# A change to a kernel

A Trainium2 kernel in raw Bass. Each change is traced through the code before it is run; then its result is given, and at the end why.

## The inputs

From the reference program:

~~~python
kernel_name = 'mk_adaln_attn_ffn_d1_seqx_r4_589c89'
~~~

The reference program's inputs, by name, type and shape:

~~~text
x: float32 [8, 512, 256]
fside_16xSxS_0: float32 [16, 512, 512]
cond_64: float32 [8, 64]
mask_BxS_bk0: bool [8, 512]
L0_cond_g_in: float32 [256]
L0_cond_null_attn_bias: float32 [16]
L0_cond_Wq: float32 [256, 1024]
L0_cond_Wkv: float32 [256, 128]
L0_cond_Wo: float32 [1024, 256]
L0_cond_g_out: float32 [256]
L0_attn_Wq: float32 [256, 256]
L0_attn_bq: float32 [256]
L0_attn_Wdown: float32 [256, 64]
L0_attn_bdown: float32 [64]
L0_attn_Wup: float32 [64, 512]
L0_attn_bup: float32 [512]
L0_attn_Wout: float32 [256, 256]
L0_attn_bout: float32 [256]
L0_cond2_wt: float32 [8, 256]
L0_cond2_wg: float32 [8, 64]
L0_cond2_w_gate: float32 [8, 256, 128]
L0_cond2_w_up: float32 [8, 256, 128]
L0_cond2_w_down: float32 [8, 128, 256]
L0_cond2_sw_gate: float32 [256, 256]
L0_cond2_sw_up: float32 [256, 256]
L0_cond2_sw_down: float32 [256, 256]
L0_ffn_in_proj_w: float32 [768, 256]
L0_ffn_in_proj_b: float32 [768]
L0_ffn_out_proj_w: float32 [256, 256]
L0_ffn_out_proj_b: float32 [256]
L0_ffn_ln1_g: float32 [256]
L0_ffn_ln1_b: float32 [256]
L0_ffn_ln2_g: float32 [256]
L0_ffn_ln2_b: float32 [256]
L0_ffn_w_group: float32 [256, 4]
L0_ffn_b_group: float32 [4]
L0_ffn_w_expert: float32 [4, 256, 2]
L0_ffn_b_expert: float32 [4, 2]
L0_ffn_w1: float32 [8, 256, 512]
L0_ffn_b1: float32 [8, 512]
L0_ffn_w2: float32 [8, 512, 256]
L0_ffn_b2: float32 [8, 256]
~~~

## The kernel

This version passes the check below. Parts that the changes do not touch are left out, as marked.

~~~python
from contextlib import ExitStack
import numpy as np
import concourse.bass as bass
from concourse import mybir
F32 = mybir.dt.float32
F32R = mybir.dt.float32r
I32 = mybir.dt.int32
U8 = mybir.dt.uint8
BF16 = mybir.dt.bfloat16
ALU = mybir.AluOpType
ACT = mybir.ActivationFunctionType
AX = mybir.AxisListType.X
P = 128
NB = 8
S = 512
# ... lines 16 to 19 left out
NN = NB * NT
# ... lines 21 to 26 left out
E8, M = 8, 128
NS_E = 2 * NN + E8
CAP = NN * P
F = 512
NS_H = NN + E8 - 1
ROW = D + 2
class Dry:
# ... lines 34 to 38 left out
    def value_load(self, *a, **k):
        return 0
# ... lines 41 to 44 left out
        self.idle, self.over, self.count, self.landed = {True: [], False: []}, set(), {}, []
# ... lines 46 to 55 left out
    def did(self, name, *key):
        step = 16 if name[:2] in ("d_", "i_") else 1
        if not self.real:
            if name not in self.sem:
                self.begin(name)
            assert name not in self.over, name
            i = self.sem[name][0]
            self.count[i] += step
            assert key not in self.value[name], (name, key)
            self.value[name][key] = self.count[i]
        return self.sem[name][1], step
# ... lines 67 to 76 left out
    def wait_ge(self, *conds):
        if not self.c.real:
            return
        want = {}
        flat = list(conds)
        while flat:
            x = flat.pop(0)
            if isinstance(x, list):
                flat = x + flat
            elif x is not None:
                i, sem = self.c.sem[x[0]]
                v = self.c.value[x[0]][x[1:]]
                if v > max(self.seen.get(i, 0), want.get(i, (0, 0))[0]):
                    want[i] = (v, sem)
        for i, (v, sem) in want.items():
            self.e.wait_ge(sem, v)
            self.seen[i] = v
class Cell:
    def __init__(self, ap, *over):
        self.ap, self.over = ap, list(over)
# ... lines 97 to 104 left out
        if key not in self.taken:
# ... lines 106 to 112 left out
class Arena:
    def __init__(self, nc, start, end):
        self.nc, self.start, self.pos, self.end = nc, start, start, end
    def __call__(self, name, shape, dt=F32):
        size = int(np.prod(shape[1:])) * mybir.dt.size(dt)
        at = (self.pos + 31) // 32 * 32
        self.pos = at + size
        assert self.pos <= self.end, (name, self.pos, self.end)
        return self.nc.alloc_sbuf_tensor_at(name, list(shape), dt, offset=at)
class Spaces:
    def __init__(self, *arenas):
        self.arenas = arenas
    def __call__(self, name, shape, dt=F32):
        size = int(np.prod(shape[1:])) * mybir.dt.size(dt)
        for a in self.arenas:
            if (a.pos + 31) // 32 * 32 + size <= a.end:
                return a(name, shape, dt)
        raise AssertionError((name, size, [a.end - a.pos for a in self.arenas]))
def at(name, *key):
    return (name, *key)
# ... lines 133 to 181 left out
    yield [("kv2", b, t)]
def head_middle(b, t):
    for u in range(4):
        yield [("hs", b, t, u)]
    yield [("hs_soft", b, t)]
    yield [("hs_sum", b, t)]
    for u in range(4):
        yield [("hv", b, t, u)]
    yield [("hv_end", b, t)]
def head_back(b, t):
    yield [("turn_o", b, t)]
    yield []
    yield [("x1", b, t)]
def head_steps(b):
    yield [("turn_h", b, 0)]
    yield [("turn_h", b, 1)]
    yield [("lat", b)]
    for i in range(NT + 3):
        parts = []
        if i >= 3:
            parts.append((head_back(b, i - 3), 3))
        if i < NT:
            parts.append((head_front(b, i), 2))
        if 1 <= i <= NT:
            parts.append((head_middle(b, i - 1), 11))
        yield from weave(*parts)
def last_heads():
    b = NB - 1
    start = [[("turn_h", b, 0)], [("turn_h", b, 1)], [("lat", b)]]
    start += [x for t in range(2) for x in head_front(b, t)]
    one = list(weave((head_middle(b, 0), 11), (head_middle(b, 1), 11), (head_front(b, 2), 2))) + list(head_front(b, 3))
    two = list(weave((head_middle(b, 2), 11), (head_middle(b, 3), 11), (head_back(b, 0), 3), (head_back(b, 1), 3)))
# ... lines 214 to 220 stand in the diff
    half = H // 2
    last = NB * half
    def step(m):
        new, old, done = m < last, 1 <= m <= last, 2 <= m <= last + 1
        n, o, d = [(x // half, x % half) for x in (m, m - 1, m - 2)]
        score = lambda t: [("score", *n, t)] if new else []
        soft = lambda t: [("soft", *n, t)] if new else []
        turn = lambda *lots: [("turn_p", o[0], 2 * o[1] + j, lot) for j, lot in lots] if old else []
        x = [("values", *d)] if done else []
        yield x + ([("causal", m)] if m < half else []) + score(0) + ([("divide", *d)] if done else [])
        yield turn((0, 0), (0, 1)) + ([("nulls", *n)] if new else []) + soft(0)
        yield ([("normal", *o)] if old else []) + ([("queries", (m + 1) // half, (m + 1) % half)] if m + 1 < last else [])
        yield score(1)
        yield turn((0, 2), (1, 0)) + soft(1) + ([("spread", *o)] if old else [])
        x = [("project", *d)] if done else []
        end = done and d[1] == half - 1
        yield x + ([("pn_turn", d[0])] if end else [])
        yield score(2)
        yield turn((1, 1), (1, 2)) + soft(2) + ([("null", d[0], 0)] if end else [])
        yield [("null", d[0], 1), ("norm_o", d[0], 0)] if end else []
        yield score(3) + ([("norm_o", d[0], 1)] if end else [])
        yield [("turn_r", *o)] if old else []
        yield soft(3)
    side, hd = [], None
    for m in range(last + 2):
        if m >= half and m - half < CLEARS:
            out.append(("clear", m - half))
        if m == FOLD_AT:
            out.append(("fold_value",))
        if m % half == 1 and m // half + 1 < NB:
            side.append([pre_steps(m // half + 1), 0.18, 0.0])
        if m >= half + 2 and (m - 2) % half == 0:
# ... lines 253 to 265 left out
def setup_one(k, nc, ins):
    k.split = (k.hi - 160000) // 32 * 32
    sb, top = Arena(nc, k.base, k.split), Arena(nc, k.split, k.hi)
# ... lines 269 to 317 left out
    k.zh = top("zh", [P, ROW])
# ... lines 319 to 323 left out
        cell.over = [at("wn1", 0), at("wn1", 1)]
# ... lines 325 to 339 left out
    ins, did = k.ins, k.c.did
# ... lines 341 to 355 left out
    ins, did = k.ins, k.c.did
    nvc = ins["cond"][1:2, :].rearrange("a d -> d a")
    def once(name, dst, src):
        sp.dma_start(dst, src).then_inc(*did("d_" + name, 0))
    load_bias(k, sp, 1)
    once("wo", cols(k.wo), ins["cond_wo"].rearrange("(c p) n -> p c n", p=P))
    load_bias(k, sp, 2)
    for j in range(2):
        sp.dma_start(k.nv[DH * j:DH * j + DH, :], nvc).then_inc(*did("d_nv", j))
    for g in range(3, 8):
        load_bias(k, sp, g)
    once("gout", cols(k.gout), ins["g_out"])
    once("awq", cols(k.awq), ins["attn_wq"].rearrange("(c p) n -> p c n", p=P))
    once("bq", cols(k.bq), row(ins["attn_bq"]))
    once("wd", cols(k.wd), ins["attn_wdown"].rearrange("(c p) n -> p c n", p=P))
    once("bdn", cols(k.bd), ins["attn_bdown"].rearrange("(n o) -> n o", o=1))
    sp.dma_start(k.wup[0:DH, :], ins["attn_wup"]).then_inc(*did("d_wup", 0))
    sp.dma_start(k.wup[DH:DH + 1, :], ins["attn_bup"].rearrange("(o n) -> o n", o=1)).then_inc(*did("d_wup", 1))
    once("wout", cols(k.wout), ins["attn_wout"].rearrange("(c p) n -> p c n", p=P))
    once("bout", cols(k.bout), row(ins["attn_bout"]))
def sync_one_steps(k, sp, w, order):
    ins, did = k.ins, k.c.did
    xv = ins["x"].rearrange("b (t p) d -> b p t d", p=P)
    for step, *key in order:
        if step == "keys":
            b = key[0]
            m8 = k.mrow.of(b)
            w.wait_ge(m8.room)
            sp.dma_start(m8.ap[:, :], ins["mask"][b:b + 1, :].bitcast(U8).broadcast_to([P, S])).then_inc(*did(f"d_mrow{b % 2}", b))
            if b + 1 < NB:
                w.wait_ge(at("turn_x", b, 0), at("turn_x", b, 1))
                sp.dma_start(cols(k.xin), xv[b + 1]).then_inc(*did("d_xin", b + 1))
        elif step == "rest":
# ... lines 389 to 395 stand in the diff
            for t in range(NT):
                sp.dma_start(x1_tile(k, NB - 1, t), ins["x"][NB - 1, t * P:(t + 1) * P, :]).then_inc(*did("d_xl", t))
        elif step == "turn_o" and key[0] < NB - 1:
            b, t = key
            x = k.xr.of((b, t))
            w.wait_ge(x.room)
            sp.dma_start(x.ap[:, :], ins["x"][b, t * P:(t + 1) * P, :]).then_inc(*did(f"d_xr{t % 2}", b, t))
        elif step == "x1":
            b, t = key
            w.wait_ge(at("x1", b, t))
            sp.dma_start(k.x1d[b * NT + t], x1_tile(k, b, t)).then_inc(*did(f"d_x1_{t % 2}", b, t))
def tensor_one(k, pe, w, order):
    did, ident = k.c.did, k.ident
    for step, *key in order:
        if step == "turn_x":
            b, c = key
            m = k.rM.take(("turn_x", b, c), at("xnT", b, c))
            w.wait_ge(at("d_ident", 0), m.room)
            for t in range(NT):
                w.wait_ge(at("norm_x", b, t))
                i = pe.transpose(m.ap[:, t * P:(t + 1) * P], k.xin[:, t, c * P:(c + 1) * P], ident[:, :])
            i.then_inc(*did("turn_x", b, c))
        elif step == "keys":
            b = key[0]
            m = k.rM.take(("keys", b), at("kcp", b))
            xn = k.xnT.of(b)
            w.wait_ge(at("xnT", b, 0), at("xnT", b, 1), at("d_wk", 1), m.room)
            for c in range(2):
                i = pe.matmul(m.ap, k.wk[:, c, :, :], xn.ap[:, c, :], start=(c == 0), stop=(c == 1))
            i.then_inc(*did("kmm", b))
        elif step == "vals":
            b = key[0]
# ... lines 428 to 464 left out
                          start=False, stop=True, tile_position=(DH * j, 0)).then_inc(*did("S", b, p, t, j))
# ... lines 466 to 563 left out
def vector_one(k, dv, w, order):
    did = k.c.did
    rM, rS = k.rM, k.rS
    for step, *key in order:
# ... lines 568 to 573 left out
        elif step == "fold_key":
            w.wait_ge(at("d_wq", 0), at("d_nk", 0))
            for c in range(2):
# ... lines 577 to 580 left out
                dv.tensor_reduce(k.wvn[:, c, DH:VN], t3, AX, ALU.add).then_inc(*did("wn1", c))
# ... lines 582 to 592 left out
        elif step == "keys":
# ... lines 594 to 596 left out
            dv.tensor_scalar(mn.ap[:, :], m8.ap[:, :], 1.0, -NEG, ALU.subtract, ALU.mult).then_inc(*did("maskm", b))
        elif step == "vals":
# ... lines 599 to 605 left out
            dv.scalar_tensor_tensor(sn.ap[:, :, :], m3[:, :, DH:VN], -1.0, k.nb[:, :, :], ALU.mult, ALU.subtract).then_inc(*did("snl", b))
# ... lines 607 to 616 left out
                dv.tensor_tensor_reduce(pb.ap[:, j, SEG[t]:SEG[t] + n], rS.of(("S", b, p, t, j)).ap[:, 0:n],
                                        k.bias[:, h, CAUSAL[t]:CAUSAL[t + 1]], -1.0, sn.ap[:, t, h:h + 1], ALU.add, ALU.min,
                                        ms.ap[:, 0, j, t:t + 1]).then_inc(*did("ttr", b, p, t, j))
# ... lines 620 to 645 left out
        elif step == "norm_o":
# ... lines 647 to 651 left out
            for j in range(2):
                dv.tensor_scalar(k.hn[:, 2 * u + j, :], k.acc[u][:, j * D:(j + 1) * D], n["mv"][:, j, 0:1], n["rs"][:, j:j + 1],
                                 ALU.subtract, ALU.mult).then_inc(*did("norm_o", b, 2 * u + j))
# ... lines 655 to 665 left out
        elif step == "hs_soft":
# ... lines 667 to 671 left out
            dv.tensor_reduce(sm.ap[:, 0, :], s3, AX, ALU.max).then_inc(*did("hs_x", b, t))
            w.wait_ge(at("hs_x", b, t))
            dv.tensor_tensor(s3, s3, sm.ap[:, 0, :].unsqueeze(2).broadcast_to([P, H, H]), ALU.subtract).then_inc(*did("hs_d", b, t))
        elif step == "hs_sum":
# ... lines 676 to 678 left out
            dv.tensor_reduce(sm.ap[:, 1, :], heads(s.ap[:, :]), AX, ALU.add).then_inc(*did("hs_s", b, t))
# ... lines 680 to 693 left out
    did = k.c.did
# ... lines 695 to 712 left out
        one, two = q3[:, 4 * u:4 * u + 4, :].unsqueeze(2).broadcast_to([P, 4, H, 16]), k3.unsqueeze(1).broadcast_to([P, 4, H, 16])
# ... lines 714 to 717 left out
        one, two = s3[:, 4 * u:4 * u + 4, :].unsqueeze(2).broadcast_to([P, 4, 16, H]), v3.unsqueeze(1).broadcast_to([P, 4, 16, H])
        w.wait_ge(at("hs_e", b, t), at("kv2c", b, t, 1), pv.room)
    e.tensor_tensor(out, one, two, ALU.mult).then_inc(*k.c.did(*product_done(step, b, t, u)))
def product_sum(k, dv, w, step, b, t, u):
# ... lines 722 to 729 left out
    dv.tensor_reduce(heads(dst.ap[:, :])[:, 4 * u:4 * u + 4, :], src, AX, ALU.add).then_inc(*k.c.did(step + "_r", b, t, u))
# ... lines 731 to 735 left out
def scalar_one(k, ac, w, order):
    did = k.c.did
    rM, rS = k.rM, k.rS
    for step, *key in order:
# ... lines 740 to 750 left out
        elif step == "clear":
            i, z = key[0], k.zt[:, :].unsqueeze(1)
            w.wait_ge(at("zero", 0))
            n = CAP * E8 // CLEARS
# ... lines 755 to 837 left out
def gpsimd_one(k, po, w, order):
    did = k.c.did
    for step, *key in order:
        if step == "causal":
            g = key[0]
            w.wait_ge(at(f"d_bias{g}", NT - 1))
            for t in range(NT):
                d = k.bias[:, 2 * g:2 * g + 2, CAUSAL[t] + P * t:CAUSAL[t + 1]]
                po.affine_select(out=d, in_=d, compare_op=ALU.is_ge, fill=NEG, base=0, pattern=[[0, 2], [-1, P]],
# ... lines 847 to 878 left out
GT = GB * NT
# ... lines 880 to 886 left out
def order_tail():
    start, one, two, end = last_heads()
# ... lines 889 to 910 left out
    for part in end:
# ... lines 912 to 921 left out
def setup_two(k, nc, ins):
    sb, low = Arena(nc, k.split, k.hi), Arena(nc, k.base + 17 * 1024, k.split)
# ... lines 924 to 926 left out
    k.yd = nc.dram_tensor("y_scratch", [NN, P, D], F32).ap()
    k.yed = nc.dram_tensor("ye_scratch", [NS_E * P, D], F32).ap()
# ... lines 929 to 931 left out
    k.before = sb("ew_before", [P, E8, E8])
# ... lines 933 to 953 left out
    k.tot = sb("e_tot", [P, 4, E8])
# ... lines 955 to 974 left out
    at_ = Arena(nc, k.base, k.base + 17 * 1024)
    k.mwqk = at_("mw_wqk", [P, 2, NT * P])
    k.mwv = at_("mw_wv", [P, 2, D])
    k.mbqk = at_("mw_bqk", [P, NT + 2])
    k.mbv = at_("mw_bv", [P, D])
    k.at_mwo = at_.pos
    k.mwo = at_("mw_wo", [P, 2, D])
    k.mbo = at_("mw_bo", [P, D])
    k.mg1 = at_("mw_g1", [P, D])
    k.mb1 = at_("mw_b1", [P, D])
    k.at_mx = (at_.pos + 31) // 32 * 32
    k.mx = at_("m_x", [P, NT, D])
    k.end2 = at_.pos
# ... lines 988 to 992 left out
    did, ins = k.c.did, k.ins
# ... lines 994 to 1046 left out
def tensor_two(k, pe, w, order):
    did, ident = k.c.did, k.ident
    for step, *key in order:
# ... lines 1050 to 1115 left out
        elif step == "expert":
# ... lines 1117 to 1127 left out
            if 0 <= j - 1 < NS_E // 2:
                n = j - 1
                w.wait_ge(at("e_te1", 0))
                for u in range(2):
                    k.ereg[n, u] = pe.value_load(k.tei[0:1, 2 * n + u:2 * n + u + 1], min_val=0, max_val=E8 - 1)
# ... lines 1133 to 1155 left out
def vector_two(k, dv, w, order):
    did = k.c.did
    for step, *key in order:
# ... lines 1159 to 1167 left out
        elif step == "gate":
# ... lines 1169 to 1174 left out
            for u in range(2):
# ... lines 1176 to 1179 left out
                dv.tensor_reduce(gates[u], gv, AX, ALU.add).then_inc(*did("gate_b", g, u))
# ... lines 1181 to 1223 left out
def wide8(t, n):
    return t.unsqueeze(1).broadcast_to([P, n, E8])
def count(k, dv, w, g):
    did = k.c.did
# ... lines 1228 to 1242 left out
    dv.tensor_tensor(exc[:, :, :], inc[:, :, :], mt, ALU.subtract).then_inc(*did("c_exc", g, 0))
# ... lines 1244 to 1246 left out
    if g:
        w.wait_ge(at("c_tot", g - 1))
        dv.tensor_tensor(exc[:, :, :], exc[:, :, :], wide8(k.upto[:, g - 1, :], n), ALU.add).then_inc(*did("c_more", g))
# ... lines 1250 to 1256 left out
    dv.tensor_tensor(row[:, :, :], exc[:, :, :], wide8(k.place[:, 0:E8], n), ALU.add).then_inc(*did("c_row", g, 0))
# ... lines 1258 to 1260 left out
    dv.tensor_reduce(k.spos[:, n0:n1, :].rearrange("p t u -> p (t u)"), row[:, :, :], AX, ALU.add).then_inc(*did("c_row", g, 2))
# ... lines 1262 to 1264 left out
def slots(k, dv, w):
    did = k.c.did
    n = 2 * NN
    tot, nt, first, base = [k.tot[:, i, :] for i in range(4)]
    w.wait_ge(at("c_more", LAST))
    dv.tensor_tensor(tot, k.upto[:, LAST - 1, :], k.inc[LAST][:, 2 * NT - 1, :], ALU.add).then_inc(*did("s_tot", 0))
    w.wait_ge(at("s_tot", 0))
    dv.tensor_tensor(k.more[:, :, :], tot.unsqueeze(2).broadcast_to([P, E8, n]),
                     k.thr[:, 0:n].unsqueeze(1).broadcast_to([P, E8, n]), ALU.is_gt).then_inc(*did("s_tot", 1))
    w.wait_ge(at("s_tot", 1))
    dv.tensor_reduce(nt, k.more[:, :, :], AX, ALU.add).then_inc(*did("s_tot", 2))
    w.wait_ge(at("s_tot", 2))
    dv.tensor_tensor(k.more[:, :, 0:E8], k.before[:, :, :], wide8(nt, E8), ALU.mult).then_inc(*did("s_tot", 3))
    w.wait_ge(at("s_tot", 3))
    dv.tensor_reduce(first, k.more[:, :, 0:E8], AX, ALU.add).then_inc(*did("s_first", 0))
    w.wait_ge(at("s_first", 0))
    dv.tensor_scalar(base, first, 128.0, None, ALU.mult).then_inc(*did("s_base", 0))
    te, own, at_ = [k.tev[:, i, :] for i in range(3)]
    dv.tensor_tensor(k.isin[:, :, :], k.iota[:, 0:NS_E].unsqueeze(2).broadcast_to([P, NS_E, E8]), wide8(first, NS_E),
                     ALU.is_ge).then_inc(*did("s_in", 0))
    w.wait_ge(at("s_in", 0))
    dv.tensor_reduce(te, k.isin[:, :, :], AX, ALU.add).then_inc(*did("s_te", 0))
    w.wait_ge(at("s_te", 0))
    dv.tensor_tensor(k.isin[:, :, :], k.isin[:, :, :], wide8(first, NS_E), ALU.mult).then_inc(*did("s_in", 1))
    dv.tensor_scalar(te, te, 1.0, None, ALU.subtract).then_inc(*did("s_te", 1))
    w.wait_ge(at("s_in", 1))
    dv.tensor_reduce(own, k.isin[:, :, :], AX, ALU.max).then_inc(*did("s_own", 0))
    w.wait_ge(at("s_own", 0), at("s_te", 1))
    dv.tensor_tensor(at_, k.iota[:, 0:NS_E], own, ALU.subtract).then_inc(*did("s_own", 1))
    dv.tensor_copy(k.tei[:, :], te).then_inc(*did("e_te1", 0))
    w.wait_ge(at("s_own", 1))
    dv.tensor_scalar(at_, at_, float(NN - 1), float(P), ALU.min, ALU.mult).then_inc(*did("s_own", 2))
    w.wait_ge(at("s_own", 2))
    dv.scalar_tensor_tensor(own, te, float(CAP), at_, ALU.mult, ALU.add).then_inc(*did("s_own", 3))
    w.wait_ge(at("s_own", 3))
    dv.tensor_scalar(k.gix[:, :], own, k.place[:, E8:E8 + 1], None, ALU.add).then_inc(*did("gix", 0))
def places(k, dv, w, g):
    did = k.c.did
# ... lines 1303 to 1306 left out
    dv.tensor_tensor(row[:, :, :], k.exc[g][:, :, :], wide8(k.tot[:, 3, :], n), ALU.add).then_inc(*did("p_row", g, 0))
# ... lines 1308 to 1310 left out
    dv.tensor_reduce(k.spos[:, n0:n1, :].rearrange("p t u -> p (t u)"), row[:, :, :], AX, ALU.add).then_inc(*did("p_row", g, 2))
    w.wait_ge(at("p_row", g, 2))
    dv.tensor_copy(k.epos[:, :].rearrange("p (u t) -> p t u", u=2)[:, n0:n1, :], k.spos[:, n0:n1, :]).then_inc(*did("e_posi", g))
def route(k, dv, w, step, g):
    did = k.c.did
    n0, n1 = LOT[g]
    GT = n1 - n0
# ... lines 1318 to 1321 left out
    if step == "r_soft":
        w.wait_ge(at("e_lgc", g))
        dv.tensor_reduce(col(0), lv, AX, ALU.max).then_inc(*did("r_s", g, 0))
        w.wait_ge(at("r_s", g, 0))
        dv.tensor_tensor(lv, lv, wide(0), ALU.subtract).then_inc(*did("r_s", g, 1))
    elif step == "r_rank":
        w.wait_ge(at("r_exp", g))
        dv.tensor_reduce(col(1), lv, AX, ALU.add).then_inc(*did("r_r", g, 0))
# ... lines 1330 to 1334 left out
        own = lv.unsqueeze(3).broadcast_to([P, GT, E8, E8])
# ... lines 1336 to 1338 left out
        dv.tensor_tensor(c1, oth, own, ALU.is_equal).then_inc(*did("r_k", g, 0))
        dv.tensor_tensor(c0, oth, own, ALU.is_gt).then_inc(*did("r_k", g, 1))
    elif step == "r_cnt":
        prior = k.before[:, :, :].unsqueeze(1).broadcast_to([P, GT, E8, E8])
# ... lines 1343 to 1347 left out
        dv.tensor_reduce(gv, c0, AX, ALU.add).then_inc(*did("r_c", g, 2))
# ... lines 1349 to 1353 left out
    did = k.c.did
# ... lines 1355 to 1403 left out
def gpsimd_two(k, po, w, order):
    did = k.c.did
    for step, *key in order:
        if step == "scatter":
            n = key[0]
            w.wait_ge(at("c_pos", lot(n // NT)), at("d_ze", CLEARS - 1), at(f"d_ex1_{n // NT}", 0) if n < NN - NT else at("x1", NB - 1, NT - 1))
# ... lines 1410 to 1435 left out
def spread(b, steps):
    return [[x for at_, part in steps if at_ == SLOTS * b + s for x in part] for s in range(SLOTS)]
# ... lines 1438 to 1446 left out
def period(b):
    out = [[] for _ in range(SLOTS)]
    more = [x for y in range(1, NB) for x in prepared(y)] + [x for y in range(NB - 1) for x in finished(y)]
    more += [(SLOTS * (y - 2) + at_, part) for y in range(2, NB) for at_, part in fetch_steps(y).items()]
# ... lines 1451 to 1512 left out
def order_three():
# ... lines 1514 to 1519 left out
    out += [("h_score", NB - 1), ("h_back", NB - 1), ("h_gate", HLAST), ("h_count", HLAST)]
    return out + [("h_scatter", n) for n in range(*HLOT[HLAST])] + [("h_slots",)]
def setup_three(k, nc, ins):
# ... lines 1523 to 1532 left out
    ring = [[None] * 6 for _ in range(3)]
# ... lines 1534 to 1554 left out
    k.of = sb("m_of", [P, S])
# ... lines 1556 to 1560 left out
    end = (sb.pos + 31) // 32 * 32
# ... lines 1562 to 1572 left out
    k.x2b = [q(f"h_x2_{b}", [P, NT, ROW]) for b in range(3)] + [y(f"h_x2_{b}", [P, NT, ROW]) for b in (3, 4)]
    k.x2b += [mid(f"h_x2_{b}", [P, NT, ROW]) for b in (5, 6)] + [late("h_x2_7", [P, NT, ROW])]
    k.hxT.cells[1].ap[1] = y("h_xT11", [P, S])
    k.early = dict(q=q, w=area(k.base, k.at_mwo - k.base), x=x, mx=area(at_v + 2 * four, 2 * NT * P * 4),
                   v0=area(at_v, four), end=Arena(nc, end, k.hi))
    k.spare = [mid, late, area(at_v + four, four), Arena(nc, at_p, end), k.early["end"]]
# ... lines 1579 to 1584 left out
    did, ins = k.c.did, k.ins
# ... lines 1586 to 1622 left out
    did, ident = k.c.did, k.ident
# ... lines 1624 to 1702 left out
    did, last = k.c.did, {}
# ... lines 1704 to 1709 left out
    for p, ring in enumerate((k.qa, k.qb)):
# ... lines 1711 to 1742 left out
def vector_three(k, dv, w, order):
    did = k.c.did
    for step, *key in order:
# ... lines 1746 to 1765 left out
        elif step == "m_max":
# ... lines 1767 to 1769 left out
            dv.tensor_reduce(x.ap[:, t, 64 * half:64 * half + 64].rearrange("p (i r) -> p i r", i=2)[:, :, 2],
                             score_ring(k, b, g, t, half).of((b, g, t, half)).ap, AX, ALU.max).then_inc(*did("m_max", b, g, t, half))
# ... lines 1772 to 1791 left out
        elif step == "f_norm":
            b, t = key
            z, n = k.zb[t].of((b, t)), tile_norm(k, t)
            if b == NB - 1:
                dv.scalar_tensor_tensor(z.ap[:, :], z.ap[:, :], n["mv"][:, 0, 0:1], k.mg1[:, :], ALU.subtract, ALU.mult).then_inc(*did("m_xn", b, t))
# ... lines 1797 to 1800 left out
            dv.tensor_scalar(z.ap[:, :], z.ap[:, :], n["mv"][:, 0, 0:1], n["rs"][:, 0:1], ALU.subtract, ALU.mult).then_inc(*did("m_xn", b, t))
def scalar_three(k, ac, w, order):
    did, ins = k.c.did, k.ins
# ... lines 1804 to 1843 left out
def gpsimd_three(k, po, w, order):
    did = k.c.did
    for step, *key in order:
# ... lines 1847 to 1855 left out
        elif step == "p_qk" and key[2]:
# ... lines 1857 to 1860 left out
            po.tensor_tensor(kb.ap[:, :], z.ap[:, :], bits(qa), ALU.subtract).then_inc(*did("m_kl", b, g))
            w.wait_ge(qb.room)
            po.tensor_tensor(qb.ap[:, :], z.ap[:, :], bits(qa), ALU.subtract).then_inc(*did("m_ql", b, g))
# ... lines 1864 to 1878 left out
        elif step == "f_out":
            b, t = key
            n = tile_norm(k, t)
            w.wait_ge(at("lnm_ve", b, t))
            po.tensor_tensor(n["rs"][:, 0:1], n["ve"][:, 0:1], k.mhalf[:, 0:1], ALU.pow).then_inc(*did("lnm_rs", b, t))
        elif step == "f_norm" and key[0] < NB - 1:
            b, t = key
            z = k.zb[t].of((b, t))
            w.wait_ge(at("m_xn", b, t))
            po.tensor_tensor(z.ap[:, :], z.ap[:, :], k.mg1[:, :], ALU.mult).then_inc(*did("m_lg", b, t))
            w.wait_ge(at("m_lg", b, t))
            if b >= NB - 2:
                w.wait_ge(scored(NB - 1, 1))
            out = z.ap[:, :] if b < NB - 2 else k.x2b[b][:, t, 0:D]
            po.tensor_tensor(out, z.ap[:, :], k.mb1[:, :], ALU.add).then_inc(*did("m_lb", b, t))
HLOT = ((0, NN - 2 * NT), (NN - 2 * NT, NN - NT), (NN - NT, NN))
HLAST = len(HLOT) - 1
HX, HZ, HG = 10, 6, 4
def hlot(b):
    return max(0, b - (NB - 3))
def count_ring(k, g):
    return k.hX if g == 1 else k.hA
def order_four():
    return [("h_more",)] + [("h_expert", j) for j in range(NS_H + 4)] + [("h_end",)]
def setup_four(k, nc, ins):
    k.order4 = order_four()
    e, sb = k.early, Spaces(*k.spare)
    k.hsm = e["w"]("h_sm", [P, 13, NN, 4])
    k.hlg = e["mx"]("h_lg", [P, NN, 12])
    k.hlgT = Ring([e["x"](f"h_lgT{i}", [12, S]) for i in range(2)])
    k.cw = e["mx"]("h_cw", [P, NN, E8])
    k.hoh = e["mx"]("h_oh", [P, NN, E8])
    k.hcum = [[e["v0"](f"h_cum{g}{i}", [P, n1 - n0, E8]) for i in range(3)] for g, (n0, n1) in enumerate(HLOT)]
    k.hmore = e["v0"]("h_more", [P, E8, NN])
    k.hin = e["v0"]("h_in", [P, NS_H, E8])
    k.hin2 = e["q"]("h_in2", [P, NS_H, E8])
    k.htot = e["v0"]("h_tot", [P, HLAST + 4, E8])
    k.hte = e["v0"]("h_te", [P, 5, NS_H])
    k.hgix = e["v0"]("h_gix", [P, NS_H], I32)
    k.htei = e["v0"]("h_tei", [P, NS_H], I32)
    k.hspos = e["v0"]("h_spos", [P, NN])
    k.hsposi = e["v0"]("h_sposi", [P, NN], I32)
    k.wgx = e["end"]("hw_gx", [P, 2, 12])
    k.bgx = e["end"]("hw_bgx", [12, 1])
    k.hbefore = e["end"]("hw_before", [P, E8, E8])
    k.hupper = e["end"]("hw_upper", [P, P])
    k.hthr = e["end"]("hw_thr", [P, NN])
    k.hiota = e["end"]("hw_iota", [P, NS_H])
    k.hplace = e["end"]("hw_place", [P, E8 + 1])
    k.hones = e["end"]("h_ones", [P, P])
    k.b2 = sb("hw_b2", [P, E8 * D])
    k.g2 = sb("hw_g2", [P, D])
    k.hsT = Ring([sb(f"h_sT{i}", [P, 2, P]) for i in range(3)])
    k.hxs = Ring([sb(f"h_xs{i}", [P, ROW]) for i in range(HX)])
    k.w1 = Ring([sb(f"hw_w1{i}", [P, 2, F]) for i in range(3)])
    k.hhT = Ring([sb(f"h_hT{i}", [P, 4, P]) for i in range(2)])
    k.hz = Ring([sb(f"h_z{i}", [P, D]) for i in range(HZ)])
    k.hxg = Ring([sb(f"h_xg{i}", [P, D]) for i in range(HG)])
    k.lnh = ln_tiles(sb, "h_ln", 3)
    free = score(SLOTS * (NB - 1) + LEAD - 2)
    bank = [Cell(k.ps[:, i, :], at("m_max", *free) if i < 2 else None) for i in range(8)]
    for i in (2, 3):
        bank[i].over = [at("m_exp", NB - 1, G4 - 1, NT - 1, j) for j in range(2)]
    k.hA, k.hB = Ring(bank[0:1]), Ring(bank[1:2])
    k.hX, k.hH, k.hD = Ring(bank[0:2]), Ring([Cell(k.ps[:, i:i + 2, :], *bank[i].over) for i in (2, 4)]), Ring(bank[6:8])
    k.exch, k.inch = [None] * len(HLOT), [None] * len(HLOT)
def sync_four(k, sp, w, order):
    did, ins = k.c.did, k.ins
    def load(name, i, dst, src):
        sp.dma_start(dst, src).then_inc(*did("d_" + name, i))
    for step, *key in order:
        if step == "h_tables":
            load("gx", 0, k.wgx[:, :, 0:4], ins["w_group"].rearrange("(c p) g -> p c g", p=P))
            load("bg", 0, k.bgx[0:4, :], ins["b_group"].rearrange("(n o) -> n o", o=1))
            load("bx", 0, k.bgx[4:12, :], ins["b_expert"].rearrange("(n o) -> n o", o=1))
            for g in range(4):
                for c in range(2):
                    load("gx", 1 + 2 * g + c, k.wgx[:, c, 4 + 2 * g:6 + 2 * g], ins["w_expert"][g, c * P:(c + 1) * P, :])
            load("htab", 0, cols(k.hbefore), ins["c_before"])
            load("htab", 1, cols(k.hupper), ins["c_upper"])
            load("htab", 2, cols(k.hthr), ins["c_thr"][:, 0:NN])
            load("htab", 3, cols(k.hiota), ins["c_iota"][:, 0:NS_H])
            load("htab", 4, cols(k.hplace), ins["c_place"])
        elif step == "h_load":
            w.wait_ge(scored(NB - 1, 1) if key[0] else scored(NB - 2, G4 - 1))
            w.wait_ge(at("m_v", NB - 1, NT - 1), at("m_ga", NB - 1, NT - 1, 1))
            for b in (NB - 3,) if key[0] else range(NB - 3):
                w.wait_ge([at(f"d_x2_{t}", b, t) for t in range(NT)])
                load(f"hx2{b}", 0, k.x2b[b][:, :, 0:D], k.x2d[b * NT:(b + 1) * NT].rearrange("t p d -> p t d"))
        elif step == "h_more":
            load("b2", 0, cols(k.b2), row(ins["b2"].rearrange("x d -> (x d)")))
            load("g2", 0, cols(k.g2), row(ins["ln2_g"]))
        elif step == "h_expert":
            j = key[0]
            for n in range(3) if j == 0 else [j + 2]:
# ... lines 1974 to 1980 stand in the diff
                    r = sp.value_load(k.htei[0:1, n:n + 1], min_val=0, max_val=E8 - 1)
                    sp.dma_start(t.ap[:, :, :], ins["w1"][bass.ds(r, 1)].rearrange("o (c p) f -> p (o c) f", p=P)).then_inc(*did(f"d_w1{n % 3}", n))
        elif step == "h_end":
            w.wait_ge([at(f"i_out{n % HZ}", n) for n in range(NS_H - HZ, NS_H)])
def tensor_four(k, pe, w, order):
    did, ident = k.c.did, k.ident
    for step, *key in order:
        if step == "h_turn":
            b = key[0]
            for c in range(2):
                m = k.hA.take(("turn", b, c), at("h_xT", b, c))
                w.wait_ge(at(f"d_hx2{b}", 0) if b < NB - 2 else at("m_lb" if b < NB - 1 else "m_lv", b, NT - 1), m.room)
                for t in range(NT):
                    i = pe.transpose(m.ap[:, t * P:(t + 1) * P], k.x2b[b][:, t, c * P:(c + 1) * P], ident[:, :])
                i.then_inc(*did("h_tr", b, c))
        elif step == "h_score":
            b = key[0]
            m, xt = k.hA.take(("score", b), at("h_lgT", b)), k.hxT.of(b)
            w.wait_ge(at("h_xT", b, 1), at("d_gx", 8), at("d_bg", 0), at("d_bx", 0), m.room)
            for c in range(2):
                i = pe.matmul(m.ap[0:12, :], k.wgx[:, c, :], xt.ap[c][:, :], start=(c == 0), stop=(c == 1))
            i.then_inc(*did("h_lg", b))
        elif step == "h_back":
            b = key[0]
            l = k.hlgT.of(b)
            g = hlot(b)
            if b * NT == HLOT[g][0]:
                w.wait_ge(k.hB.take(g, at("h_lgc", g)).room)
            m = k.hB.of(g)
            w.wait_ge(at("h_lgT", b))
            for t in range(NT):
                n = b * NT + t - HLOT[g][0]
# ... lines 2013 to 2022 left out
        elif step == "h_expert":
            j = key[0]
            if j < NS_H:
                if j == 0:
                    for n in range(NS_H):
                        k.hxs.take(n, at("h_sT_t", n), at("h_z", n), at(f"i_hxg{n % HG}", n), at(f"i_out{n % HZ}", n))
# ... lines 2029 to 2033 left out
            if 0 <= j - 1 < NS_H:
                n = j - 1
                w.wait_ge(at("h_tei", 0))
                k.hreg[n] = pe.value_load(k.htei[0:1, n:n + 1], min_val=0, max_val=E8 - 1)
# ... lines 2038 to 2046 left out
            if 0 <= j - 2 < NS_H:
# ... lines 2048 to 2054 left out
def vector_four(k, dv, w, order):
    did = k.c.did
    for step, *key in order:
# ... lines 2058 to 2065 left out
        elif step == "h_expert":
            j = key[0]
            if 0 <= j - 1 < NS_H:
                n = j - 1
                w.wait_ge(at("h_tei", 0))
                k.hreg_v[n] = dv.value_load(k.htei[0:1, n:n + 1], min_val=0, max_val=E8 - 1)
            if 0 <= j - 3 < NS_H:
# ... lines 2073 to 2075 left out
                dv.scalar_tensor_tensor(z.ap[:, :], z.ap[:, :], l["rs"][:, n % 2:n % 2 + 1], k.hxg.of(n).ap[:, :], ALU.mult, ALU.add).then_inc(*did("h_res", n))
            if 0 <= j - 2 < NS_H:
                n = j - 2
                i, l, x = n % 2, k.lnh[n // 2 % 3], k.hxs.of(n).ap
                z = k.hz.take(n, at(f"i_out{n % HZ}", n))
# ... lines 2081 to 2090 left out
                dv.scalar_tensor_tensor(z.ap[:, :], z.ap[:, :], l["mv"][:, i, 0:1], k.g2[:, :], ALU.subtract, ALU.mult).then_inc(*did("h_cen", n))
def hcount(k, dv, w, g):
    did = k.c.did
# ... lines 2094 to 2098 left out
    for b in range(n0 // NT, n1 // NT):
        dv.tensor_reduce(k.x2b[b][:, :, D:D + 1].rearrange("p t o -> p (t o)"), k.cw[:, b * NT:(b + 1) * NT, :], AX, ALU.add).then_inc(*did("h_gs", b))
        dv.tensor_scalar(k.x2b[b][:, :, D + 1:D + 2].rearrange("p t o -> p (t o)").bitcast(I32), k.hiota[:, b * NT:(b + 1) * NT],
                         float(P), k.hplace[:, E8:E8 + 1], ALU.mult, ALU.add).then_inc(*did("h_id", b))
    mr, mt = [count_ring(k, g).of(("count", g)).ap[:, i:i + n * E8].rearrange("p (t x) -> p t x", x=E8) for i in (0, 256)]
    w.wait_ge(at("hc_mm", g, 1))
    c = k.hcum[g]
    dv.tensor_copy(c[0][:, :, :], mt).then_inc(*did("hc_cum", g, 0))
    a, s, i = 0, 1, 0
    while s < n:
        p, q = c[a], c[1 - a]
        w.wait_ge(at("hc_cum", g, i))
        dv.tensor_copy(q[:, 0:s, :], p[:, 0:s, :])
        dv.tensor_tensor(q[:, s:n, :], p[:, s:n, :], p[:, 0:n - s, :], ALU.add).then_inc(*did("hc_cum", g, i + 1))
        a, s, i = 1 - a, 2 * s, i + 1
    inc, exc, row_ = c[a], c[1 - a], c[2]
    w.wait_ge(at("hc_cum", g, i))
    dv.tensor_tensor(exc[:, :, :], inc[:, :, :], mt, ALU.subtract).then_inc(*did("hc_exc", g, 0))
    w.wait_ge(at("hc_exc", g, 0))
    dv.tensor_tensor(exc[:, :, :], mr, exc[:, :, :], ALU.add).then_inc(*did("hc_exc", g, 1))
    w.wait_ge(at("hc_exc", g, 1))
    if g:
        w.wait_ge(at("hc_tot", g - 1))
        dv.tensor_tensor(exc[:, :, :], exc[:, :, :], wide8(k.htot[:, g - 1, :], n), ALU.add).then_inc(*did("hc_more", g))
        w.wait_ge(at("hc_more", g))
        if g < HLAST:
            dv.tensor_tensor(k.htot[:, g, :], inc[:, n - 1, :], k.htot[:, g - 1, :], ALU.add).then_inc(*did("hc_tot", g))
    else:
        dv.tensor_copy(k.htot[:, 0, :], inc[:, n - 1, :]).then_inc(*did("hc_tot", 0))
        w.wait_ge(at("d_htab", 4))
    dv.tensor_tensor(row_[:, :, :], exc[:, :, :], wide8(k.hplace[:, 0:E8], n), ALU.add).then_inc(*did("hc_row", g, 0))
    w.wait_ge(at("hc_row", g, 0))
    dv.tensor_tensor(row_[:, :, :], row_[:, :, :], oh, ALU.mult).then_inc(*did("hc_row", g, 1))
    w.wait_ge(at("hc_row", g, 1))
    dv.tensor_reduce(k.hspos[:, n0:n1], row_[:, :, :], AX, ALU.add).then_inc(*did("hc_row", g, 2))
    w.wait_ge(at("hc_row", g, 2))
    dv.tensor_copy(k.hsposi[:, n0:n1], k.hspos[:, n0:n1]).then_inc(*did("hc_pos", g))
    k.exch[g], k.inch[g] = exc, inc
def hslots(k, dv, w):
    did = k.c.did
    tot, nt, first, base = [k.htot[:, i, :] for i in range(HLAST, HLAST + 4)]
    n = HLOT[HLAST][1] - HLOT[HLAST][0]
    w.wait_ge(at("hc_more", HLAST))
    dv.tensor_tensor(tot, k.htot[:, HLAST - 1, :], k.inch[HLAST][:, n - 1, :], ALU.add).then_inc(*did("hs_tot", 0))
    w.wait_ge(at("hs_tot", 0))
    dv.tensor_tensor(k.hmore[:, :, :], tot.unsqueeze(2).broadcast_to([P, E8, NN]),
                     k.hthr[:, :].unsqueeze(1).broadcast_to([P, E8, NN]), ALU.is_gt).then_inc(*did("hs_tot", 1))
    w.wait_ge(at("hs_tot", 1))
    dv.tensor_reduce(nt, k.hmore[:, :, :], AX, ALU.add).then_inc(*did("hs_tot", 2))
    w.wait_ge(at("hs_tot", 2))
    dv.tensor_tensor(k.hmore[:, :, 0:E8], k.hbefore[:, :, :], wide8(nt, E8), ALU.mult).then_inc(*did("hs_tot", 3))
    w.wait_ge(at("hs_tot", 3))
# ... lines 2151 to 2161 stand in the diff
    dv.tensor_reduce(te, k.hin[:, :, :], AX, ALU.add).then_inc(*did("hs_te", 0))
    dv.tensor_tensor(k.hin2[:, :, :], k.hin[:, :, :], wide8(tot, NS_H), ALU.mult).then_inc(*did("hs_in2", 0))
    w.wait_ge(at("hs_te", 0))
    dv.tensor_tensor(k.hin[:, :, :], k.hin[:, :, :], wide8(first, NS_H), ALU.mult).then_inc(*did("hs_in", 1))
    dv.tensor_scalar(te, te, 1.0, None, ALU.subtract).then_inc(*did("hs_te", 1))
    w.wait_ge(at("hs_in2", 0))
    dv.tensor_reduce(end, k.hin2[:, :, :], AX, ALU.max).then_inc(*did("hs_end", 0))
    w.wait_ge(at("hs_in", 1))
    dv.tensor_reduce(own, k.hin[:, :, :], AX, ALU.max).then_inc(*did("hs_own", 0))
    w.wait_ge(at("hs_own", 0), at("hs_te", 1))
    dv.tensor_tensor(at_, slot, own, ALU.subtract).then_inc(*did("hs_own", 1))
    dv.tensor_copy(k.htei[:, :], te).then_inc(*did("h_tei", 0))
    w.wait_ge(at("hs_own", 1))
    dv.tensor_scalar(at_, at_, float(P), k.hplace[:, E8:E8 + 1], ALU.mult, ALU.add).then_inc(*did("hs_own", 2))
    w.wait_ge(at("hs_own", 2))
    dv.scalar_tensor_tensor(own, te, float(CAP), at_, ALU.mult, ALU.add).then_inc(*did("hs_own", 3))
    w.wait_ge(at("hs_own", 3), at("hs_end", 0))
    dv.tensor_tensor(k.hgix[:, :], own, end, ALU.min).then_inc(*did("hgix", 0))
def gating(k, dv, w, g):
    did = k.c.did
    n0, n1 = HLOT[g]
    G, X, n = 4, 2, n1 - n0
    l, s_, wv = k.hlg[:, n0:n1, :], k.hsm[:, :, n0:n1, :], k.cw[:, n0:n1, :]
    gl, xl = l[:, :, 0:4], l[:, :, 4:12].rearrange("p t (g x) -> p t g x", g=G)
    col = lambda i: s_[:, i, :, 0]
    wide = lambda i: s_[:, i, :, 0].unsqueeze(2).broadcast_to([P, n, G])
    quad = lambda i: s_[:, i, :, :]
    qwide = lambda i: s_[:, i, :, :].unsqueeze(3).broadcast_to([P, n, G, X])
    w.wait_ge(at("m_AV", NB - 2, G4 - 1, NT - 1), at("m_mT", NB - 1, G4 - 1), at("m_vc", NB - 1, NT - 1))
    w.wait_ge(at("h_lgb", HLOT[g][1] // NT - 1))
    dv.tensor_copy(l, k.hB.of(g).ap[:, 0:n * 12].rearrange("p (t e) -> p t e", t=n)).then_inc(*did("h_lgc", g))
    w.wait_ge(at("h_lgc", g))
    dv.tensor_reduce(col(0), gl, AX, ALU.max)
    dv.tensor_reduce(quad(1), xl, AX, ALU.max).then_inc(*did("hg_max", g))
    w.wait_ge(at("hg_max", g))
    dv.tensor_tensor(gl, gl, wide(0), ALU.subtract)
    dv.tensor_tensor(xl, xl, qwide(1), ALU.subtract).then_inc(*did("hg_sub", g))
    w.wait_ge(at("hg_exp", g))
    dv.tensor_reduce(col(2), gl, AX, ALU.add)
    dv.tensor_reduce(quad(3), xl, AX, ALU.add).then_inc(*did("hg_add", g))
    w.wait_ge(at("hg_add", g))
    dv.reciprocal(col(4), col(2))
    dv.reciprocal(quad(5), quad(3)).then_inc(*did("hg_rec", g))
    w.wait_ge(at("hg_rec", g))
    dv.tensor_tensor(gl, gl, wide(4), ALU.mult)
    dv.tensor_tensor(xl, xl, qwide(5), ALU.mult).then_inc(*did("hg_p", g))
    w.wait_ge(at("hg_p", g))
    dv.tensor_reduce(col(6), gl, AX, ALU.max).then_inc(*did("hg_top", g))
    dv.tensor_reduce(quad(1), xl, AX, ALU.max).then_inc(*did("hg_topx", g))
    w.wait_ge(at("hg_top", g))
    dv.tensor_tensor(quad(7), gl, wide(6), ALU.is_ge).then_inc(*did("hg_is", g))
    w.wait_ge(at("hg_is", g), at("d_htab", 3))
    pairs = wv.rearrange("p t (g x) -> p t g x", g=G)
# ... lines 2215 to 2217 left out
    for i in range(G):
        w.wait_ge(at("hg_cnt", g, i))
        dv.tensor_reduce(s_[:, 8, :, i], s_[:, 9:13, :, i].rearrange("p j t -> p t j"), AX, ALU.add).then_inc(*did("hg_num", g, i))
# ... lines 2221 to 2232 left out
    dv.tensor_tensor(pairs[:, :, :, 1], quad(7), pairs[:, :, :, 0], ALU.subtract).then_inc(*did("hg_out", g))
def scalar_four(k, ac, w, order):
    did, ins = k.c.did, k.ins
    for step, *key in order:
# ... lines 2237 to 2244 left out
            b = key[0]
            l = k.hlgT.take(b, at("h_lgb", b))
            w.wait_ge(at("h_lg", b), at("d_myd", NB - 1), at("m_tr", NB - 1, 1), l.room)
            ac.activation(l.ap[:, :], k.hA.of(("score", b)).ap[0:12, :], ACT.Identity, bias=k.bgx[:, 0:1]).then_inc(*did("h_lgT", b))
        elif step == "h_gate":
            g = key[0]
            l = k.hlg[:, HLOT[g][0]:HLOT[g][1], :]
            w.wait_ge(at("hg_sub", g))
            ac.activation(l, l, ACT.Exp).then_inc(*did("hg_exp", g))
        elif step == "h_expert":
            j = key[0]
            if j < NS_H:
                t = k.hsT.take(j, at("h_h", j, 3))
                w.wait_ge(at("h_sT_t", j), t.room)
                ac.activation(t.ap[:, :, :], k.hX.of(("e", j)).ap[:, 0:D].rearrange("p (c k) -> p c k", c=2), ACT.Copy).then_inc(*did("h_sT", j))
            if 0 <= j - 1 < NS_H:
                n = j - 1
                w.wait_ge(at("h_tei", 0))
                r = ac.value_load(k.htei[0:1, n:n + 1], min_val=0, max_val=E8 - 1)
                t, m = k.hhT.take(n, at("h_o", n)), k.hH.of(("e", n))
                for f in range(4):
                    w.wait_ge(at("h_h", n, f // 2 * 2 + 1), at("d_hw", E8, 0), t.room)
                    ac.activation(t.ap[:, f, :], m.ap[:, f // 2, f % 2 * P:(f % 2 + 1) * P], ACT.Relu, bias=k.b1[:, bass.ds(r * 4 + f, 1)]).then_inc(*did("h_relu", n, f))
def gpsimd_four(k, po, w, order):
    did = k.c.did
    for step, *key in order:
        if step == "h_scatter":
            n = key[0]
            w.wait_ge(at("h_gs", n // NT), at("h_id", n // NT), at("hc_pos", hlot(n // NT)))
            po.indirect_dma_start(k.xhd, bass.IndirectOffsetOnAxis(ap=k.hsposi[:, n:n + 1], axis=0), k.x2b[n // NT][:, n % NT, :],
                                  None).then_inc(*did("i_hsc", n))
        elif step == "h_expert":
# ... lines 2277 to 2283 stand in the diff
                n = j
                x, r = k.hxs.of(n), k.hxg.take(n, at("h_res", n))
                w.wait_ge(at(f"d_hxs{n % HX}", n), r.room)
                po.indirect_dma_start(r.ap[:, :], None, k.x1c.rearrange("t p d -> (t p) d"),
                                      bass.IndirectOffsetOnAxis(ap=x.ap[:, D + 1:D + 2].bitcast(I32), axis=0),
                                      bounds_check=NN * P - 1, oob_is_err=False).then_inc(*did(f"i_hxg{n % HG}", n))
            if 0 <= j - 2 < NS_H:
                n = j - 2
                i, l = n % 2, k.lnh[n // 2 % 3]
                w.wait_ge(at("h_ve", n), at("mhalf", 0))
                po.tensor_tensor(l["rs"][:, i:i + 1], l["ve"][:, i:i + 1], k.mhalf[:, 0:1], ALU.pow).then_inc(*did("h_rs", n))
ONE = frozenset("x_last turn_h lat q2 kv2 hs hs_soft hs_sum hv hv_end turn_o x1".split())
class Kernel:
    def __init__(self, nc, ctx, ins, out):
        self.nc, self.ins, self.out = nc, ins, out
        self.c = Counts(nc, ctx)
        self.fence = ctx.enter_context(nc.semaphore("fence"))
        self.ps = ctx.enter_context(nc.psum_tensor("ps", [P, 8, 512], F32))
# ... lines 2302 to 2308 stand in the diff
        self.ident = sb("ident", [P, P])
        self.mhalf = sb("mhalf", [P, NT])
        self.epos = sb("e_pos2", [P, 2 * NN], I32)
        self.egate = sb("e_gate2", [P, 2 * NN])
        self.base = sb.pos
        self.ereg, self.hreg, self.hreg_v = {}, {}, {}
        setup_one(self, nc, ins)
        setup_two(self, nc, ins)
        setup_three(self, nc, ins)
        setup_four(self, nc, ins)
def row(v):
    return v.rearrange("(o n) -> o n", o=1).broadcast_to([P, v.shape[0]])
def sync_program(k, sp, w, part):
    if part == 0:
        sync_one(k, sp, w)
    elif part == 1:
        for x in k.tail + k.order2:
            (sync_one_steps if x[0] in ONE else sync_two)(k, sp, w, [x])
    elif part == 2:
        for x in k.order3:
            (sync_four if x[0][:2] == "h_" else sync_three)(k, sp, w, [x])
    else:
        sync_four(k, sp, w, k.order4)
def tensor_program(k, pe, w, part):
    if part == 0:
        tensor_one(k, pe, w, k.order1)
    elif part == 1:
        for x in k.tail + k.order2:
            (tensor_one if x[0] in ONE else tensor_two)(k, pe, w, [x])
    elif part == 2:
        for x in k.order3:
            (tensor_four if x[0][:2] == "h_" else tensor_three)(k, pe, w, [x])
    else:
# ... lines 2342 to 2420 left out
def constants():
    before = np.tril(np.ones((8, 8), np.float32), -1)
    wide = lambda v: np.ascontiguousarray(np.broadcast_to(v.astype(np.float32), (P, v.size)))
    return {
# ... lines 2425 to 2427 left out
        "c_place": np.concatenate([wide(np.arange(E8) * CAP), np.arange(P, dtype=np.float32)[:, None]], 1),
# ... lines 2429 to 2462 left out
def kernel(**inputs):
# ... lines 2464 to 2467 left out
    ins = {k: nc.dram_tensor("in_" + k, v.shape, mybir.dt.from_np(v.dtype), kind="ExternalInput").ap()
           for k, v in arrays.items()}
    out = nc.dram_tensor("out_y", (NB, S, D), F32, kind="ExternalOutput").ap()
# ... lines 2471 to 2473 left out
~~~

## The check

Each version is built for the chip and then run in the instruction-level simulator with its race detector on. The run must end, and the outputs must be finite and agree with the reference within bounds. A version can fail by a data race, a semaphore race, a deadlock, NaN or inf, wrong values, a read of memory that it has not written, or a refusal by the build. The simulator fills memory that was never written with NaN and refuses most reads of bytes that still belong to an earlier tile. The race detector takes semaphore waits and drains, with what follows from them, as order. Queue order serves between TensorE's matmuls and transposes, except in the row-tile case below; on another engine it does not order a compute instruction's write after an earlier compute instruction's read, whatever the distance. It also counts as data races, when nothing orders them, two engines on one PSUM bank and 32-partition quadrant, reads included; two matmuls from different row tiles of one tiling mode into one bank and quadrant; and two Pool instructions in which different Q7 cores both read or both write the same 16 partitions, the cores being counted from each operand's start partition. A wait on an engine's compute instruction covers its earlier compute instructions. Most reads of SBUF or PSUM bytes last written under another tensor's name are refused, padding included.

## Change 1, to the kernel above

~~~diff
--- before.py
+++ after.py
@@ -214,7 +214,7 @@
     return start, one, two, list(weave((head_back(b, 2), 3), (head_back(b, 3), 3)))
 CLEARS = 32
 FOLD_AT = 4
-HROWS = 6
+HROWS = E8 * CAP + (NS_H - NN + 1) * P
 def order_one():
     out = [("ln_x", 0), ("norm_x", 0), ("fold_key",), ("turn_x", 0, 0), ("turn_x", 0, 1), ("keys", 0), ("vals", 0),
            ("queries", 0, 0), ("rest",)]
@@ -389,7 +389,7 @@
             sync_rest(k, sp)
         elif step == "clear":
             w.wait_ge(at("zero", 1))
-            i, n = key[0], E8 * CAP // CLEARS
+            i, n = key[0], HROWS // CLEARS // P * P
             sp.dma_start(k.xhd[i * n:(i + 1) * n, :].rearrange("(n p) d -> p n d", p=P),
                          k.zh[:, :].unsqueeze(1).broadcast_to([P, n // P, ROW])).then_inc(*did("d_zh", i))
         elif step == "x_last":
@@ -1974,7 +1974,7 @@
                 if n < NS_H:
                     x = k.hxs.of(n)
                     w.wait_ge(at("hgix", 0), at("i_hsc", NN - 1), x.room)
-                    r = sp.value_load(k.hgix[0:1, n:n + 1], min_val=0, max_val=E8 * CAP - P)
+                    r = sp.value_load(k.hgix[0:1, n:n + 1], min_val=0, max_val=HROWS - P)
                     sp.dma_start(x.ap[:, :], k.xhd[bass.ds(r, P), :]).then_inc(*did(f"d_hxs{n % HX}", n))
                     t = k.w1.take(n, at("h_h", n, 3))
                     w.wait_ge(at("h_tei", 0), t.room)
@@ -2151,11 +2151,8 @@
     dv.tensor_reduce(first, k.hmore[:, :, 0:E8], AX, ALU.add).then_inc(*did("hs_first", 0))
     w.wait_ge(at("hs_first", 0))
     te, own, at_, end, slot = [k.hte[:, i, :] for i in range(5)]
-    dv.tensor_scalar(base[:, 0:1], nt[:, E8 - 1:E8], first[:, E8 - 1:E8], 1.0, ALU.add, ALU.subtract).then_inc(*did("hs_base", 0))
     dv.scalar_tensor_tensor(tot, tot, 1.0, k.hplace[:, 0:E8], ALU.subtract, ALU.add).then_inc(*did("hs_tot", 4))
-    w.wait_ge(at("hs_base", 0))
-    dv.tensor_scalar(slot, k.hiota[:, :], base[:, 0:1], None, ALU.min).then_inc(*did("hs_slot", 0))
-    w.wait_ge(at("hs_slot", 0))
+    slot = k.hiota[:, :]
     dv.tensor_tensor(k.hin[:, :, :], slot.unsqueeze(2).broadcast_to([P, NS_H, E8]), wide8(first, NS_H),
                      ALU.is_ge).then_inc(*did("hs_in", 0))
     w.wait_ge(at("hs_in", 0), at("hs_tot", 4))
@@ -2277,7 +2274,7 @@
             j = key[0]
             if 0 <= j - 4 < NS_H:
                 n = j - 4
-                w.wait_ge(at("h_res", n), at(f"i_out{(n - 1) % HZ}", n - 1) if n else None)
+                w.wait_ge(at("h_res", n))
                 po.indirect_dma_start(k.out.rearrange("b s d -> (b s) d"), bass.IndirectOffsetOnAxis(ap=k.hxs.of(n).ap[:, D + 1:D + 2].bitcast(I32), axis=0),
                                       k.hz.of(n).ap[:, :], None, bounds_check=NN * P - 1, oob_is_err=False).then_inc(*did(f"i_out{n % HZ}", n))
             if j < NS_H:
@@ -2302,7 +2299,7 @@
         self.x1d = nc.dram_tensor("x1_scratch", [NN, P, D], F32).ap()
         self.x2d = nc.dram_tensor("x2_scratch", [NN, P, D], F32).ap()
         self.x1c = nc.dram_tensor("x1c_scratch", [NN, P, D], F32).ap()
-        self.xhd = nc.dram_tensor("xh_scratch", [E8 * CAP, ROW], F32).ap()
+        self.xhd = nc.dram_tensor("xh_scratch", [HROWS, ROW], F32).ap()
         self.xed = nc.dram_tensor("xe_scratch", [E8 * CAP, D], F32).ap()
         self.lo, self.hi = nc.sbuf_base, nc.sbuf_usable_end
         sb = Arena(nc, self.lo, self.hi)
~~~

### Trace

1. Hunks in order.
 (a) `HROWS` changes from 6 to `E8 * CAP + (NS_H - NN + 1) * P`.
 (b) The clear step's chunk becomes `HROWS // CLEARS // P * P` rows of `k.xhd`.
 (c) `sp.value_load` of `k.hgix` gets `max_val=HROWS - P`.
 (d) In `hslots`, `hs_base` and `hs_slot` go, and `slot` becomes `k.hiota[:, :]` unclamped. It feeds `k.hin`, `at_` and so `k.hgix`.
 (e) The Pool output scatter no longer waits on `i_out` of `n - 1`.
 (f) `k.xhd` gets `HROWS` rows.

2. Numbers. NT = 512/128 = 4, NN = 32, CAP = 32*128 = 4096, E8 = 8, NS_H = 32+8-1 = 39. HROWS = 32768 + 8*128 = 33792. The DRAM tensor grows by 1024 rows of `ROW` floats, and no SBUF is involved. `HROWS` could appear in a left-out line; none of the printed lines uses it elsewhere.

3. Clear chunk: 33792 // 32 = 1056, then 1056 // 128 * 128 = 1024. The old value, 32768 // 32, was 1024 too. Trip 0 clears rows 0..1023, trip 16 clears 16384..17407, trip 31 clears 31744..32767. Rows 32768..33791 are therefore never cleared. Does anything read them? That depends on the start row, taken up in step 6.

4. Removed producers in `hslots`. `hs_base` and `hs_slot` were waited on only in the removed lines, as far as printed. The remaining order: `first` is written under `hs_first`, waited on before this block; `tot` is rewritten in place under `hs_tot` 4, waited on with `hs_in` 0 before `hin2`. Its earlier reader, the `is_gt` compare, is covered by `hs_tot` 1. The direct read of `k.hiota` needs the load `d_htab` 3, and `gating` waits `at("d_htab", 3)` on the same Vector queue; `k.hplace` is covered by `d_htab` 4 in `hcount`. No stale read arises here.

5. Operand forms. `k.hiota` is `[P, NS_H]` F32, the shape that the `hte` row had, so `slot.unsqueeze(2).broadcast_to([P, NS_H, E8])` and `tensor_tensor(at_, slot, own, ...)` keep legal shapes. `base` is left unused, which is harmless in Python.

6. What start rows arise now? For slot s, `te` is the count of experts with first <= s, less one. `own` becomes `te*CAP + (s - first_te)*128 + p`. `end` is the maximum of `tot_e - 1 + e*CAP` over those experts, the last filled row. `hgix` is the `ALU.min` of the two, and the DMA takes partition 0 only: `k.hgix[0:1, n:n + 1]`. First trip, s = 0 with expert 0 non-empty: row 0. A middle slot, second tile of expert 3: 12288 + 128, below `end` because that tile holds tokens. A slot past the last used tile: te = 7, and 28672 + (s - first_7)*128 is at or above 28672 + tot_7, so `min` gives r = 28672 + tot_7 - 1. The rows do not run on into the new tail; the clamp by `end` pulls every surplus slot back to the last real token of expert 7.

7. Does the read then touch uncleared rows? It covers r..r+127, which passes 32767 only when tot_7 is 3970 or more of 4096 tokens. With routing spread over eight experts that is not to be expected. All other rows are either cleared by `d_zh` or scattered by `i_hsc`. `max_val` = 33664 admits r, so the bounds hold.

8. How many surplus slots are there? Used tiles are the sum of ceil(tot_e/128), which lies between 32 and 39 for 4096 tokens in all. It is 39 only when the eight tails pad to 896 rows, an average of 112 of 127. Ordinary counts give about 36, so slots such as 36, 37 and 38 are surplus. Suppose 36 used: slot 35 holds expert 7's last tile with its last token inside, and slots 36, 37, 38 each have that token in partition 0, followed by cleared rows.

9. Where do these tiles write? The scatter takes its row index from `k.hxs.of(n).ap[:, D + 1:D + 2].bitcast(I32)`, the id that `h_id` put in the token's row. So slots 35, 36, 37 and 38 all name the same row of `k.out`. The padding rows take the id in `zh`; the lines that fill it are left out. `oob_is_err=False` suggests an index beyond `NN*P - 1`, but the finding does not need that.

10. Is there an order between these writes? In the earlier form `at(f"i_out{(n - 1) % HZ}", n - 1)` put each scatter behind the previous one's completion. Now the Pool waits only for `h_res` n, which is a Vector instruction. That chain reaches `i_out` through `k.hz.take(n, at(f"i_out{n % HZ}", n))`: slot n reuses the buffer of n - 6, so scatter 38 stands behind scatter 32, not 37. `k.hxs` reuses after 10 slots, `k.hxg` after 4 through `i_hxg` and `h_res`, and none involves `i_out` of n - 1. Semaphores differ per n % 6, so they order nothing among 35..38.

11. Would the Pool queue order them? The Trainium skill's DMA page states that two DMAs through the same engine are not ordered, that a later descriptor's completion leaves an earlier write possibly unfinished, and that the completion semaphore is the order available. So scatters 36 and 37 write one DRAM row with nothing between them.

12. Are the values harmed? Both copies compute the same token with the same expert's weights, `te` = 7 in each, so either winner gives the same numbers up to rounding. The outcome is not wrong values but an unordered write pair. The earlier `h_scatter` DMAs also run unchained, yet their target rows are distinct tokens, so they are no counterexample.

13. Remaining place: `h_end` waits `i_out` of 33..38, and earlier ones come through the `hz` reuse waits. No deadlock: only a wait was removed, and `i_out` increments stay six slots apart behind the ring's wait.

14. Weighing. The uncleared tail is reached only by an extreme load on expert 7. The duplicated last token is written by every surplus slot whenever fewer than 39 tiles are used, on nearly any routing, and the wait that separated those writes is gone. The forecast is a data race on `out` between neighbouring scatters. The doubt is whether tiles happen to fill all 39 slots, or the detector does not resolve indirect rows.

Verdict before the run: it fails with a data race (chance of passing: 20 in 100).

### Result

The version failed with a data race.

~~~text
RaceCondition: Single-core race (core 0)
WRITE(out_y) without proper synchronization with prior op WRITE(out_y) that updates s117 to 912, but this WRITE only waited on s117 >= 896. Both are SDMA packets (numbered per (queue, engine) ring, over the whole run, in the order their producers registered them): prior is packet #307 on SWDGE queue 0 (qPoolDynamic) engine 13; current is packet #308 on SWDGE queue 0 (qPoolDynamic) engine 0: different SDMA engines of one queue, and nothing but a waited semaphore orders packets across engines. Remedy: wait the earlier DMA's semaphore before issuing the later one, or keep every packet of one dest [cut]
Prior Instruction I-31481 :  PL DMACopy out=[dt.float32@out_y_set:[[256, 4096], [1, 256]]] in=[dt.float32@h_z0_330_set:[[256, 128], [1, 256]], dt.int32@h_xs6_321_set+257:[[258, 128], [1, 1]], R[Pool_val_4095_31479]] queue=qPoolDynamic mode=Copy oob_is_err=False cce_op=AluOpType.bypass single_packet=False ant_dge_precooked=False  update:S[s117]+=16
Current Instruction I-31487 :  PL DMACopy out=[dt.float32@out_y_set:[[256, 4096], [1, 256]]] in=[dt.float32@h_z1_331_set:[[256, 128], [1, 256]], dt.int32@h_xs7_322_set+257:[[258, 128], [1, 1]], R[Pool_val_4095_31485]] queue=qPoolDynamic mode=Copy oob_is_err=False cce_op=AluOpType.bypass single_packet=False ant_dge_precooked=False  update:S[s124]+=16
~~~

## Trying a fix

Steps 9 to 11 hold. `h_z0`/`h_xs6` beside `h_z1`/`h_xs7` fit scatters 36 and 37: tile 36's last token and its copy in tile 37's partition 0 (engines 13, 0). The repair drops the `min` with `end` and clears the tail then reachable. The Remedy text is cut.

~~~diff
--- before.py
+++ after.py
@@ -391,6 +391,7 @@
             w.wait_ge(at("zero", 1))
             i, n = key[0], HROWS // CLEARS // P * P
-            sp.dma_start(k.xhd[i * n:(i + 1) * n, :].rearrange("(n p) d -> p n d", p=P),
-                         k.zh[:, :].unsqueeze(1).broadcast_to([P, n // P, ROW])).then_inc(*did("d_zh", i))
+            z = HROWS if i == CLEARS - 1 else (i + 1) * n
+            sp.dma_start(k.xhd[i * n:z, :].rearrange("(n p) d -> p n d", p=P),
+                         k.zh[:, :].unsqueeze(1).broadcast_to([P, (z - i * n) // P, ROW])).then_inc(*did("d_zh", i))
         elif step == "x_last":
             for t in range(NT):
@@ -2174,5 +2175,5 @@
     dv.scalar_tensor_tensor(own, te, float(CAP), at_, ALU.mult, ALU.add).then_inc(*did("hs_own", 3))
     w.wait_ge(at("hs_own", 3), at("hs_end", 0))
-    dv.tensor_tensor(k.hgix[:, :], own, end, ALU.min).then_inc(*did("hgix", 0))
+    dv.tensor_copy(k.hgix[:, :], own).then_inc(*did("hgix", 0))
 def gating(k, dv, w, g):
     did = k.c.did
~~~

Surplus slots now start at `te * CAP + (s - first) * 128`, past expert 7's tokens, so no token id occurs twice. The highest start, 33536, stays below 33664, and trip 31 clears 2048 rows. The new risk is a tile wholly of padding: its ids are likely out of range, since they come from left-out lines, and its gather then leaves older `k.hxg` rows in place. Partial tiles already do both, so passing is likely. Chance of passing: 86 in 100.

The patched version passed the check.

The pass confirms that, with no token's id in two tiles, the scatters need no chain; it was not run on a chip. The patch cures the fault and keeps the change's aim. The cleared tail was not tested alone, and the forecast's padding ids rest on left-out lines. Left to tidy: `k.hin2`, `hs_tot` 4 and `hs_end` are still computed and waited on, though nothing reads `end`.

## Why change 1 failed

A waited completion semaphore orders two DMA writes of one row, and placing both on the same queue or engine does not; the Trainium skill's DMA page gives the rule. Before the change, `hs_slot` made surplus slots repeat the whole last tile, and the `i_out` wait on `n - 1` put those repeated writes in order.

On a chip both writes carry one token through the same expert, so by the code either order leaves the same row: likely only the checker objects (not run).

The trace in hindsight. The forecast was right. Steps 6 and 8 to 11 decided it, and they hold.

Step 6 omits an empty expert 7, where `end` gives row 28671. Step 8's 36 used tiles was a supposition; the named buffers likely mean 37. Step 9 leaves open the padding ids, which come from unprinted lines.

The race and the later pass together settle step 14's doubts: the tiles did not fill all 39 slots, and the detector tells indirect rows apart. The patched version passes with the scatters still unchained, so the repeated id was the fault.

To carry over. When a change drops a wait between indirect scatters to one DRAM tensor, check whether two of them can carry the same destination index, for instance through a remaining clamp on the gather start, and whether another waited semaphore still orders them.
